# Node phase re-pipelined: PSUM bank assignment, half-block hand-offs, and the scale-and-shift buffers

A Trainium2 kernel in raw Bass, reviewed for correctness before it was run.

## The reference

~~~python
import numpy as np
import jax
import jax.numpy as jnp
def _softmax(x, axis=-1):
    return jax.nn.softmax(x, axis=axis)
def _gelu(x):
    return jax.nn.gelu(x, approximate=True)
def _silu(x):
    return jax.nn.silu(x)
def _sigmoid(x):
    return jax.nn.sigmoid(x)
def _layernorm(x, axis=-1, eps=1e-05):
    m = jnp.mean(x, axis=axis, keepdims=True)
    v = jnp.var(x, axis=axis, keepdims=True)
    return (x - m) / jnp.sqrt(v + eps)
def _scatter_add(tgt, idx, src, axis=0):
    return tgt.at[idx].add(src)
def _segment_sum(src, seg, n):
    return jax.ops.segment_sum(src, seg, n)
kernel_name = 'mk_gnn_preln_d1_gnn_r64_8986c4'
def setup_inputs(seed: int=0):
    np.random.seed(seed)
    _w = jnp.asarray
    def _rec_inputs():
        import jax
        import jax.numpy as jnp
        _gk = jax.random.key(seed)
        x = -8.776e-05 + 1 * jax.random.normal(jax.random.fold_in(_gk, 1), (50000, 128), jnp.float32)
        src = jax.random.randint(jax.random.fold_in(_gk, 2), (25000,), 0, 50000, jnp.int32)
        dst = jax.random.randint(jax.random.fold_in(_gk, 3), (25000,), 0, 50000, jnp.int32)
        _o = jnp.argsort(dst, stable=True)
        src = src[_o]
        dst = dst[_o]
        edge_type_4 = jax.random.randint(jax.random.fold_in(_gk, 12), (25000,), 0, 4, jnp.int32)
        node_type_3 = jax.random.randint(jax.random.fold_in(_gk, 13), (50000,), 0, 3, jnp.int32)
        return (x, src, dst, edge_type_4, node_type_3)
    x, src, dst, edge_type_4, node_type_3 = _rec_inputs()
    def _L0_gnn_setup():
        import jax, jax.numpy as jnp
        import numpy as np
        import math
        N, E, D, T, R, H = (625, 10000, 128, 3, 4, 8)
        DK = D // H
        def _hgt_forward(node_inp, node_type, edge_index, edge_type, Wk, bk, Wq, bq, Wv, bv, Wa, ba, rel_pri, rel_att, rel_msg, skip, ln_g, ln_b):
            n = node_inp.shape[0]
            out_dim = Wk.shape[2]
            n_heads, d_k = (rel_att.shape[1], rel_att.shape[2])
            sqrt_dk = math.sqrt(d_k)
            rng = jnp.arange(n)
            def type_proj(W, b):
                all_t = jnp.einsum('ni,tio->tno', node_inp, W) + b[:, None, :]
                return all_t[node_type, rng]
            k = type_proj(Wk, bk)
            q = type_proj(Wq, bq)
            v = type_proj(Wv, bv)
            src, dst = (edge_index[0], edge_index[1])
            q_e = q[dst].reshape(-1, n_heads, d_k)
            k_e = k[src].reshape(-1, n_heads, d_k)
            v_e = v[src].reshape(-1, n_heads, d_k)
            k_rot = jnp.zeros_like(k_e)
            msg = jnp.zeros_like(v_e)
            n_rel = rel_att.shape[0]
            for r in range(n_rel):
                m = (edge_type == r)[:, None, None]
                k_rot = k_rot + jnp.where(m, jnp.einsum('ehd,hdf->ehf', k_e, rel_att[r]), 0.0)
                msg = msg + jnp.where(m, jnp.einsum('ehd,hdf->ehf', v_e, rel_msg[r]), 0.0)
            att = (q_e * k_rot).sum(-1) * rel_pri[edge_type] / sqrt_dk
            seg_max = jax.ops.segment_max(att, dst, num_segments=n)
            seg_max = jnp.where(jnp.isfinite(seg_max), seg_max, 0.0)
            ex = jnp.exp(att - seg_max[dst])
            denom = jax.ops.segment_sum(ex, dst, num_segments=n)[dst] + 1e-16
            alpha = ex / denom
            out_e = (msg * alpha[:, :, None]).reshape(-1, out_dim)
            aggr = jax.ops.segment_sum(out_e, dst, num_segments=n)
            h = jax.nn.gelu(aggr, approximate=False)
            trans_all = jnp.einsum('no,top->tnp', h, Wa) + ba[:, None, :]
            trans = trans_all[node_type, rng]
            a = jax.nn.sigmoid(skip)[node_type][:, None]
            res = trans * a + node_inp * (1.0 - a)
            mu = res.mean(-1, keepdims=True)
            var = ((res - mu) ** 2).mean(-1, keepdims=True)
            normed = (res - mu) * jax.lax.rsqrt(var + 1e-05)
            return normed * ln_g[node_type] + ln_b[node_type]
        key = jax.random.key(seed)
        ks = jax.random.split(key, 16)
        glorot = lambda k, shape, fan: jax.random.normal(k, shape, jnp.float32) * math.sqrt(2.0 / fan)
        inp = {'node_inp': jax.random.normal(ks[0], (N, D), jnp.float32), 'node_type': jax.random.randint(ks[1], (N,), 0, T), 'edge_index': jax.random.randint(ks[2], (2, E), 0, N), 'edge_type': jax.random.randint(ks[3], (E,), 0, R), 'Wk': glorot(ks[4], (T, D, D), 2 * D), 'bk': jnp.zeros((T, D), jnp.float32), 'Wq': glorot(ks[5], (T, D, D), 2 * D), 'bq': jnp.zeros((T, D), jnp.float32), 'Wv': glorot(ks[6], (T, D, D), 2 * D), 'bv': jnp.zeros((T, D), jnp.float32), 'Wa': glorot(ks[7], (T, D, D), 2 * D), 'ba': jnp.zeros((T, D), jnp.float32), 'rel_pri': jnp.ones((R, H), jnp.float32), 'rel_att': glorot(ks[8], (R, H, DK, DK), 2 * DK), 'rel_msg': glorot(ks[9], (R, H, DK, DK), 2 * DK), 'skip': jnp.ones((T,), jnp.float32), 'ln_g': jnp.ones((T, D), jnp.float32), 'ln_b': jnp.zeros((T, D), jnp.float32)}
        return inp
    _L0_gnn_all = _L0_gnn_setup()
    _L0_gnn_in = {k: v for k, v in _L0_gnn_all.items() if k in ('Wk', 'bk', 'Wq', 'bq', 'Wv', 'bv', 'Wa', 'ba', 'rel_pri', 'rel_att', 'rel_msg', 'skip', 'ln_g', 'ln_b')}
    del _L0_gnn_all
    return {'x': x, 'src': src, 'dst': dst, 'edge_type_4': edge_type_4, 'node_type_3': node_type_3, 'L0_gnn_Wk': _L0_gnn_in['Wk'], 'L0_gnn_bk': _L0_gnn_in['bk'], 'L0_gnn_Wq': _L0_gnn_in['Wq'], 'L0_gnn_bq': _L0_gnn_in['bq'], 'L0_gnn_Wv': _L0_gnn_in['Wv'], 'L0_gnn_bv': _L0_gnn_in['bv'], 'L0_gnn_Wa': _L0_gnn_in['Wa'], 'L0_gnn_ba': _L0_gnn_in['ba'], 'L0_gnn_rel_pri': _L0_gnn_in['rel_pri'], 'L0_gnn_rel_att': _L0_gnn_in['rel_att'], 'L0_gnn_rel_msg': _L0_gnn_in['rel_msg'], 'L0_gnn_skip': _L0_gnn_in['skip'], 'L0_gnn_ln_g': _L0_gnn_in['ln_g'], 'L0_gnn_ln_b': _L0_gnn_in['ln_b']}
def reference(x, src, dst, edge_type_4, node_type_3, L0_gnn_Wk, L0_gnn_bk, L0_gnn_Wq, L0_gnn_bq, L0_gnn_Wv, L0_gnn_bv, L0_gnn_Wa, L0_gnn_ba, L0_gnn_rel_pri, L0_gnn_rel_att, L0_gnn_rel_msg, L0_gnn_skip, L0_gnn_ln_g, L0_gnn_ln_b):
    import jax
    import jax.numpy as jnp
    def _L0_gnn_ref(node_inp, node_type, edge_index, edge_type, Wk, bk, Wq, bq, Wv, bv, Wa, ba, rel_pri, rel_att, rel_msg, skip, ln_g, ln_b):
        import jax, jax.numpy as jnp
        import numpy as np
        import math
        N, E, D, T, R, H = (625, 10000, 128, 3, 4, 8)
        DK = D // H
        def _hgt_forward(node_inp, node_type, edge_index, edge_type, Wk, bk, Wq, bq, Wv, bv, Wa, ba, rel_pri, rel_att, rel_msg, skip, ln_g, ln_b):
            n = node_inp.shape[0]
            out_dim = Wk.shape[2]
            n_heads, d_k = (rel_att.shape[1], rel_att.shape[2])
            sqrt_dk = math.sqrt(d_k)
            rng = jnp.arange(n)
            def type_proj(W, b):
                all_t = jnp.einsum('ni,tio->tno', node_inp, W) + b[:, None, :]
                return all_t[node_type, rng]
            k = type_proj(Wk, bk)
            q = type_proj(Wq, bq)
            v = type_proj(Wv, bv)
            src, dst = (edge_index[0], edge_index[1])
            q_e = q[dst].reshape(-1, n_heads, d_k)
            k_e = k[src].reshape(-1, n_heads, d_k)
            v_e = v[src].reshape(-1, n_heads, d_k)
            k_rot = jnp.zeros_like(k_e)
            msg = jnp.zeros_like(v_e)
            n_rel = rel_att.shape[0]
            for r in range(n_rel):
                m = (edge_type == r)[:, None, None]
                k_rot = k_rot + jnp.where(m, jnp.einsum('ehd,hdf->ehf', k_e, rel_att[r]), 0.0)
                msg = msg + jnp.where(m, jnp.einsum('ehd,hdf->ehf', v_e, rel_msg[r]), 0.0)
            att = (q_e * k_rot).sum(-1) * rel_pri[edge_type] / sqrt_dk
            seg_max = jax.ops.segment_max(att, dst, num_segments=n)
            seg_max = jnp.where(jnp.isfinite(seg_max), seg_max, 0.0)
            ex = jnp.exp(att - seg_max[dst])
            denom = jax.ops.segment_sum(ex, dst, num_segments=n)[dst] + 1e-16
            alpha = ex / denom
            out_e = (msg * alpha[:, :, None]).reshape(-1, out_dim)
            aggr = jax.ops.segment_sum(out_e, dst, num_segments=n)
            h = jax.nn.gelu(aggr, approximate=False)
            trans_all = jnp.einsum('no,top->tnp', h, Wa) + ba[:, None, :]
            trans = trans_all[node_type, rng]
            a = jax.nn.sigmoid(skip)[node_type][:, None]
            res = trans * a + node_inp * (1.0 - a)
            mu = res.mean(-1, keepdims=True)
            var = ((res - mu) ** 2).mean(-1, keepdims=True)
            normed = (res - mu) * jax.lax.rsqrt(var + 1e-05)
            return normed * ln_g[node_type] + ln_b[node_type]
        return _hgt_forward(node_inp, node_type, edge_index, edge_type, Wk, bk, Wq, bq, Wv, bv, Wa, ba, rel_pri, rel_att, rel_msg, skip, ln_g, ln_b)
    edge_index = jnp.stack([src, dst])
    h = jnp.maximum(_layernorm(x, axis=-1), 0.0)
    x = x + _L0_gnn_ref(h, node_type_3, edge_index, edge_type_4, L0_gnn_Wk, L0_gnn_bk, L0_gnn_Wq, L0_gnn_bq, L0_gnn_Wv, L0_gnn_bv, L0_gnn_Wa, L0_gnn_ba, L0_gnn_rel_pri, L0_gnn_rel_att, L0_gnn_rel_msg, L0_gnn_skip, L0_gnn_ln_g, L0_gnn_ln_b)
    return x
_drawn_inputs = setup_inputs
def setup_inputs(seed=0):
    import zlib
    import numpy as np
    out = dict(_drawn_inputs(seed))
    spreads = {'L0_gnn_bk': (0.0, 0.8),
     'L0_gnn_bq': (0.0, 0.8),
     'L0_gnn_bv': (0.0, 0.1),
     'L0_gnn_ba': (0.0, 0.1),
     'L0_gnn_rel_pri': (1.0, 0.6),
     'L0_gnn_skip': (1.0, 0.2),
     'L0_gnn_ln_g': (1.0, 0.2),
     'L0_gnn_ln_b': (0.0, 0.1)}
    factors = {}
    for name, (base, spread) in spreads.items():
        noise = np.random.default_rng([zlib.crc32(name.encode()), seed]).standard_normal(out[name].shape)
        drawn = base * np.exp(spread * noise) if base else spread * noise
        out[name] = jnp.asarray(drawn.astype(out[name].dtype))
    for name, factor in factors.items():
        out[name] = (out[name] * factor).astype(out[name].dtype)
    return out
~~~

## The kernel before

This version passed the check below.

Parts that the change does not touch are left out, as marked.

~~~python
import math
import concourse.bass as bass
from concourse import mybir
from contextlib import ExitStack
F32 = mybir.dt.float32
BF16 = mybir.dt.bfloat16
I32 = mybir.dt.int32
ALU = mybir.AluOpType
ACT = mybir.ActivationFunctionType
P = 128
G = 4
W = P * G
LN_EPS = 1e-05
DEN_EPS = 1e-16
FAR = 1e30
SKIP_ROW = 1 << 16
TAB = 96
class Step:
    def __init__(self, first, ring, trip=0):
        self.first, self.ring, self.trip = first, ring, trip
        self.c = first + ring * trip
        self.slot = first % ring
# ... lines 23 to 25 left out
def gnn_layer(nc, x, src, dst, etype, ntype, Wk, bk, Wq, bq, Wv, bv, Wa, ba,
              rel_pri, rel_att, rel_msg, skip, ln_g, ln_b, table, out):
    N, D = x.shape
    E = src.shape[0]
    T = Wk.shape[0]
    R, H, DK, _ = rel_att.shape
    ROW = table.shape[1]
    assert D == P and H * DK == D
    C_TYPE, C_RSTD, C_BIAS, C_RSTD_KEEP, C_BIAS_KEEP = range(D, D + 5)
    assert ROW >= D + 5
    NG = 2 * G
    NW = P * NG
    NB = -(-N // NW)
    NC = -(-E // W)
    NT = NC * G
    E_LAST = E - (NC - 1) * W
    LO = min(NT, P)
    HI = NT - LO
    FULL = E // P
    REST = E - FULL * P
    RING = 4
    ctx = ExitStack()
    with ctx:
        def sb(name, shape, dt=F32):
            return ctx.enter_context(nc.sbuf_tensor(name, shape, dt))
        sems = {}
        def sem(name):
            if name not in sems:
                sems[name] = ctx.enter_context(nc.semaphore(name))
# ... lines 55 to 62 left out
        NTAB = 6
# ... lines 64 to 74 left out
        index = sb("index", [P, NC, 3, G], I32)
        arena = sb("arena", [P, NB * NG * TAB // 2])
        hot_n = arena[:].bitcast(BF16).rearrange("p (n t) -> p n t", t=TAB)
        carved = [0]
        def carve(n):
# ... lines 80 to 82 left out
            v = arena[:, k * W:(k + n) * W]
            return v if n == 1 else v.rearrange("p (n w) -> p n w", w=W)
        hsm, hdm = carve(T), carve(T)
        km, vm = carve(R), carve(R)
# ... lines 87 to 93 left out
        hd_keep = carve(1)
        rows = sb("rows", [P, RING * NG * ROW])
        xa = rows[:].rearrange("p (s g d) -> p s g d", s=RING, g=NG)
        xd = rows[:, 0:RING * G * ROW].rearrange("p (s g d) -> p s g d", s=RING, g=G)
        xs = rows[:, RING * G * ROW:(RING + 2) * G * ROW].rearrange("p (s g d) -> p s g d", s=2, g=G)
        done_rows = sb("done_rows", [P, 2 * NG * D])
        oa = done_rows[:].rearrange("p (s g d) -> p s g d", s=2, g=NG)
        oe = done_rows[:].rearrange("p (s g d) -> p s g d", s=RING, g=G)
        tab_r1, tab_r2 = (done_rows[0:TAB, k * NTAB * D:(k + 1) * NTAB * D].rearrange("p (n d) -> p n d", n=NTAB)
                          for k in range(2))
        nt_all = sb("nt_all", [P, NB * NG], I32)
        keep_n = sb("keep_n", [P, NB * NG])
        bst = sb("bst", [P, NG, 6])
        bst2 = sb("bst2", [P, NG, 6])
        mv1 = sb("mv1", [P, NG, 2])
        mv2 = sb("mv2", [P, NG, 2])
        sc1 = sb("sc1", [P, 2, NG])
        sc2 = sb("sc2", [P, 2, 4, NG])
        hc = sb("hc", [P, 2, NG, D])
        hot_t = sb("hot_t", [TAB, RING, 2, W], BF16)
        nm = sb("nm", [P, NG, D])
        yg = sb("yg", [P, G, D])
        rows_f = nm[:].rearrange("p g d -> p (g d)")[:, 0:6 * P].rearrange("p (a k e) -> p a k e", a=2, k=3)
        tab_hi, tab_mid = (hc[0:TAB, k].rearrange("p g d -> p (g d)")[:, 0:NTAB * D // 2].bitcast(BF16)
                           .rearrange("p (n d) -> p n d", n=NTAB) for k in range(2))
        tab_lo = yg[0:TAB].rearrange("p g d -> p (g d)")[:, 0:NTAB * D // 2].bitcast(BF16)\
            .rearrange("p (n d) -> p n d", n=NTAB)
        icur = sb("icur", [P, 2, 2, G], I32)
        scur = sb("scur", [P, RING, G], I32)
        hot_e = sb("hot_e", [P, 2, G, TAB], BF16)
        hs = sb("hs", [P, G, D])
        hd = sb("hd", [P, G, D])
        tyb_s = sb("tyb_s", [P, W], BF16)
        tyb_d = sb("tyb_d", [P, RING, W], BF16)
        etb = sb("etb", [P, 2, W], I32)
        dstb = sb("dstb", [P, 2, W + 1], I32)
        same = sb("same", [P, W])
        cut = sb("cut", [P, 2, W])
        top = sb("top", [P, W + 1])
        run = sb("run", [P, 2, W + 1])
        yge2 = sb("yge2", [P, 2, W])
        psum = [ctx.enter_context(nc.psum_tensor(f"bank{i}", [P, W], F32)) for i in range(8)]
        block = ctx.enter_context(nc.Block())
        def after(eng, name, value):
            if not isinstance(value, int) or value > 0:
                eng.wait_ge(sem(name), value)
        def hold(eng, name):
            eng.sem_inc(sem(name), 1)
        HEAD = 2 * RING
        def steps(eng, body, n, depth):
            trips = (n - 2 - HEAD) // RING
            for j in range(HEAD):
                body(Step(j, RING))
            with eng.Fori(0, trips) as i:
                for u in range(RING):
                    body(Step(HEAD + u, RING, i))
            for j in range(HEAD + trips * RING, n + depth):
                body(Step(j, RING))
        def node_steps(eng, body):
            steps(eng, body, NB, 2)
        def edge_steps(eng, body):
            steps(eng, body, NC, 3)
        def live(s, k, n):
            return not isinstance(s.c, int) or 0 <= s.c - k < n
        def flat(t):
            return t.rearrange("p g d -> p (g d)")
        TAB_A, TAB_G, TAB_B, TAB_K, TAB_V, TAB_Q = range(NTAB)
        @block.sync
        def _(sp):
            w = sem("weights_in")
            sp.wait_ge(sem("cleared"), 6)
            for k, (v, shift) in enumerate(((src, 0), (dst, 0), (dst, 1))):
                sp.dma_start(rows_i[0:LO, 0, k, :],
                             v[shift:shift + LO * P].rearrange("(t e) -> t e", e=P)).then_inc(sem("index_in"), 16)
                n = FULL - LO if REST or not shift else FULL - LO - 1
                sp.dma_start(rows_i[0:n, 1, k, :],
                             v[shift + LO * P:shift + (LO + n) * P].rearrange("(t e) -> t e", e=P))\
# ... lines 171 to 178 left out
            def load_x(base, s):
                sp.dma_start(xa[:, s.slot, :, 0:D], x[bass.ds(base, NW), :].rearrange("(p j) d -> p j d", j=NG))\
                    .then_inc(sem(f"x_in{s.slot}"), 16)
            ahead = 2
# ... lines 183 to 192 left out
            for h in range(H):
# ... lines 194 to 196 left out
                sp.dma_start(pri[hrows, :],
                             rel_pri[:, h:h + 1].rearrange("r a -> a r").to_broadcast([DK, R]),
                             allow_slow_non_contiguous=True).then_inc(w, 16)
            def store(name, rows_out, sbuf, base, slot):
                sp.dma_start(rows_out[bass.ds(base, NW), :].rearrange("(p j) d -> p j d", j=NG), sbuf)\
                    .then_inc(sem(f"{name}{slot}"), 16)
            def node_body(s):
                if live(s, 0, NB):
# ... lines 205 to 207 left out
                    if last:
                        q = s.back(1)
                        sp.wait_ge(sem(f"t_out{q.slot}"), 16 * (q.round + 1))
                    store("t_out", table, xa[:, s.slot], N - NW if last else s.c * NW, s.slot)
                if live(s, -ahead, NB):
# ... lines 213 to 216 left out
                if live(s, 2, NB):
# ... lines 218 to 220 left out
                    if last:
                        q = p.back(1)
                        sp.wait_ge(sem(f"o_out{q.slot % 2}"), 16 * len(range(q.slot % 2, q.c + 1, 2)))
                    store("o_out", out, oa[:, p.slot % 2], N - NW if last else p.c * NW, p.slot % 2)
            node_steps(sp, node_body)
            for slot in range(2):
                sp.wait_ge(sem(f"o_out{slot}"), 16 * len(range(slot, NB, 2)))
            for slot in range(RING):
                sp.wait_ge(sem(f"t_out{slot}"), 16 * len(range(slot, NB, RING)))
# ... lines 230 to 248 left out
        def _(pool):
            for t in (rows_i, tab, att_w, msg_w):
                pool.memset(t[:], 0 if t is not rows_i else -1).then_inc(sem("cleared"), 1)
            pool.memset(gate_row[:], 0.0).then_inc(sem("cleared"), 1)
            pool.memset(xa[:, :, :, D + 5:ROW], 0.0).then_inc(sem("cleared"), 1)
            pool.memset(minus_half[:], -0.5).then_inc(sem("const"), 1)
            pool.memset(one[:], 1.0).then_inc(sem("const"), 1)
# ... lines 256 to 268 left out
            pool.iota(type_of_row[:], pattern=[[0, P]], base=0, channel_multiplier=1,
                      allow_small_or_imprecise_dtypes=True).then_inc(sem("const"), 1)
            def linker(name, base):
                k = [0]
# ... lines 273 to 278 left out
            def norm1(s):
# ... lines 280 to 286 left out
                link(pool.tensor_scalar(col(C_BIAS), sc1[:, 1], -1.0, None, ALU.mult))
                pool.tensor_tensor(col(C_BIAS_KEEP), col(C_BIAS), keep, ALU.mult).then_inc(sem("n_sc1"), 1)
            def norm2(s, n, mv, sc, link, done):
                link(pool.tensor_scalar(sc[:, 0, 0:n], mv[:, 0:n, 1], LN_EPS, None, ALU.add))
                link(pool.tensor_tensor(sc[:, 1, 0:n], sc[:, 0, 0:n], minus_half[:, 0:n], ALU.pow))
                link(pool.tensor_tensor(sc[:, 2, 0:n], mv[:, 0:n, 0], sc[:, 1, 0:n], ALU.mult))
                pool.tensor_scalar(sc[:, 3, 0:n], sc[:, 2, 0:n], -1.0, None, ALU.mult).then_inc(sem(done), 1)
            pool.wait_ge(sem("keep_ready"), 1)
            def node_body(s):
# ... lines 296 to 327 left out
            def edge_body(s):
                n = s.back(-1)
                if live(s, 3, NC):
                    p = s.back(3)
                    after(pool, "e_mv2", p.c + 1)
                    hold(pool, "pool_turns")
                    norm2(p, G, mv2, sc2[:, p.slot % 2], linker("pool_e2", 3 * p.c), "e_sc2")
                if live(s, -1, NC):
                    gather_indices(n)
# ... lines 337 to 339 left out
                if live(s, 3, NC):
                    after(pool, f"scattered{p.slot}", 16 * G * p.round)
                    after(pool, "e_y2", p.c + 1)
                    hold(pool, "pool_turns")
                    pool.tensor_tensor(oe[:, p.slot], xd[:, p.slot, :, 0:D],
                                       yge2[:, p.slot % 2].rearrange("p (g d) -> p g d", g=G), ALU.add)\
                        .then_inc(sem("e_out"), 1)
                    pool.tensor_copy(scur[:, p.slot], index[:, p.c, 2, :] if isinstance(p.c, int) else
                                     index[:, bass.ds(p.c, 1), 2, :].rearrange("p a g -> p (a g)"))\
                        .then_inc(sem("scur_ready"), 1)
# ... lines 350 to 352 left out
                if live(s, -1, NC):
                    gathers(n, 1)
                if live(s, 3, NC):
                    for g in range(G):
                        pool.indirect_dma_start(
                            out=out, out_offset=bass.IndirectOffsetOnAxis(ap=scur[:, p.slot, g:g + 1], axis=0),
                            in_=oe[:, p.slot, g, :], in_offset=None, bounds_check=N - 1, oob_is_err=False)\
                            .then_inc(sem(f"scattered{p.slot}"), 16)
            edge_steps(pool, edge_body)
            for slot in range(RING):
                pool.wait_ge(sem(f"scattered{slot}"), 16 * G * len(range(slot, NC, RING)))
        @block.scalar
        def _(act):
            act.wait_ge(sem("weights_in"), W_LOADS)
            act.activation(gate[:, 1, :], gate[:, 0, :], ACT.Exp, scale=-1.0).then_inc(sem("gate_exp"), 1)
            act.activation(gate_row[:, 1:2], gate_row[:, 0:1], ACT.Exp, scale=-1.0).then_inc(sem("gate_exp"), 1)
            def node_body(s):
                if live(s, 0, NB):
                    after(act, f"x_in{s.slot}", 16 * (s.round + 1))
                    after(act, "n_sc1", s.c + 1)
                    after(act, "n_res", 2 * (s.c - 1))
                    for g in range(NG):
                        row = xa[:, s.slot, g]
                        ins = act.activation(hc[:, s.slot % 2, g], row[:, 0:D], ACT.Relu,
                                             bias=row[:, C_BIAS_KEEP:C_BIAS_KEEP + 1],
                                             scale=row[:, C_RSTD_KEEP:C_RSTD_KEEP + 1])
                    ins.then_inc(sem("n_hc"), 1)
                    after(act, "n_hot_ps", s.c + 1)
                    act.activation(hot_t[:, s.slot], psum[6][0:TAB, :].bitcast(BF16).rearrange("p (k e) -> p k e", k=2),
                                   ACT.Copy).then_inc(sem("n_hot"), 1)
                if live(s, 1, NB):
                    p = s.back(1)
                    after(act, "n_sc2", p.c + 1)
                    after(act, "n_res", 2 * (p.c + 1))
                    after(act, "n_y", 2 * p.c)
                    for g in range(NG):
                        ins = act.activation(nm[:, g], psum[g // G][:, g % G * P:(g % G + 1) * P], ACT.Identity,
                                             bias=sc2[:, p.slot % 2, 3, g:g + 1], scale=sc2[:, p.slot % 2, 1, g:g + 1])
                    ins.then_inc(sem("n_nm"), 1)
            node_steps(act, node_body)
            def edge_body(s):
                c, b, a, z = s, s.back(1), s.back(2), s.back(3)
                act.activation(one[:, 1:2], one[:, 0:1], ACT.Ln)
                if live(s, 0, NC):
                    after(act, f"g_s{c.slot}", 16 * G * (c.round + 1))
                    after(act, f"g_d{c.slot}", 16 * G * (c.round + 1))
                    after(act, "e_turned", c.c)
                    for g in range(G):
                        for to, row in ((hs, xs[:, c.slot % 2, g]), (hd, xd[:, c.slot, g])):
                            ins = act.activation(to[:, g], row[:, 0:D], ACT.Relu, bias=row[:, C_BIAS:C_BIAS + 1],
                                                 scale=row[:, C_RSTD:C_RSTD + 1])
                    ins.then_inc(sem("e_h"), 1)
                if live(s, 2, NC):
                    after(act, "e_te", a.c + 1)
                    act.activation(flat(ce), flat(te), ACT.Exp).then_inc(sem("e_ce"), 1)
                if live(s, 0, NC):
                    after(act, "e_turned", c.c + 1)
                    act.activation(hot_t[:, c.slot], psum[2][0:TAB, :].bitcast(BF16).rearrange("p (k e) -> p k e", k=2),
                                   ACT.Copy).then_inc(sem("e_hot"), 1)
                if live(s, 3, NC):
                    after(act, "e_sc2", z.c + 1)
                    after(act, "e_res", z.c + 1)
                    for g in range(G):
                        ins = act.activation(nme[:, g * D:(g + 1) * D], psum[6][:, g * P:(g + 1) * P], ACT.Identity,
                                             bias=sc2[:, z.slot % 2, 3, g:g + 1], scale=sc2[:, z.slot % 2, 1, g:g + 1])
                    ins.then_inc(sem("e_nm"), 1)
                if live(s, 1, NC):
                    after(act, "e_q", b.c + 1)
                    act.activation(qs, psum[5][:], ACT.Copy).then_inc(sem("e_qs"), 1)
                    after(act, "e_same", b.c + 1)
                    act.activation(cut[:, b.slot % 2], same[:], ACT.Copy, bias=-FAR, scale=FAR).then_inc(sem("e_cut"), 1)
                if live(s, 2, NC):
                    after(act, "e_den", a.c + 1)
                    act.activation(lnd, den, ACT.Ln).then_inc(sem("e_lnd"), 1)
                    after(act, "e_lnd", a.c + 1)
                    act.activation(inv0, lnd, ACT.Exp, scale=-1.0).then_inc(sem("e_inv0"), 1)
                if live(s, 0, NC):
                    after(act, "e_spread", 2 * (c.c + 1))
                    act.activation(tyb_s[:], psum[2][:], ACT.Copy).then_inc(sem("e_tyb"), 1)
                    act.activation(tyb_d[:, c.slot], psum[5][:], ACT.Copy).then_inc(sem("e_tyb"), 1)
                if live(s, 2, NC):
# ... lines 434 to 436 left out
                    for g in range(G):
                        row = xd[:, a.slot, g]
                        ins = act.activation(hd_keep[:, g * D:(g + 1) * D], row[:, 0:D], ACT.Relu,
                                             bias=row[:, C_BIAS_KEEP:C_BIAS_KEEP + 1],
                                             scale=row[:, C_RSTD_KEEP:C_RSTD_KEEP + 1])
                    ins.then_inc(sem("e_hc"), 1)
            edge_steps(act, edge_body)
        @block.tensor
        def _(pe):
            pe.wait_ge(sem("const"), 6)
            pe.wait_ge(sem("rows_ready"), 1)
            for k in range(3):
                pe.transpose(psum[k][:, 0:LO], rows_f[0:LO, 0, k, :], ident[0:LO, 0:LO])
                pe.transpose(psum[k][:, LO:NT], rows_f[0:HI, 1, k, :], ident[0:HI, 0:HI])\
                    .then_inc(sem("cols_ps"), 1)
            pe.wait_ge(sem("tables_ready"), 1)
            pe.wait_ge(sem("index_ready"), 3)
            pe.wait_ge(sem("hot_n_ready"), 1)
            def by_type(ps, hot, tab_row, start, stop):
                for g in range(G):
                    ins = pe.matmul(ps[:, g * P:(g + 1) * P], hot[:, g * P:(g + 1) * P], tab16[:, tab_row, :],
                                    start=start, stop=stop, skip_group_check=True)
                return ins
            def node_body(s):
                if live(s, 1, NB):
                    p = s.back(1)
                    after(pe, "n_hc", p.c + 1)
                    after(pe, "n_hot", p.c + 1)
                    after(pe, "n_nm", p.c)
                    for h in range(2):
                        pe.matmul(psum[h][:], ident[:], flat(hc[:, p.slot % 2, h * G:(h + 1) * G]),
                                  start=True, stop=False, skip_group_check=True)
                        by_type(psum[h], hot_t[:, p.slot, h], TAB_A, False, True).then_inc(sem("n_res"), 1)
                if live(s, 2, NB):
                    p = s.back(2)
                    for h in range(2):
                        after(pe, "n_y", 2 * p.c - 1 + h)
                        by_type(psum[2 + h], hot_t[:, p.slot, h], TAB_G, True, True).then_inc(sem("n_g"), 1)
                        after(pe, "n_out", 2 * p.c - 1 + h)
                        pe.matmul(psum[4 + h][:], ident[:], xa[:, p.slot, h * G:(h + 1) * G, 0:D],
                                  start=True, stop=False, skip_group_check=True)
                        by_type(psum[4 + h], hot_t[:, p.slot, h], TAB_B, False, True).then_inc(sem("n_xb"), 1)
                if live(s, 0, NB):
                    after(pe, "n_hot", s.c)
                    ps = psum[6][0:TAB, :].bitcast(BF16)
                    for g in range(NG):
                        ins = pe.transpose(ps[:, g * P:(g + 1) * P],
                                           hot_n[:, bass.ds(s.c * NG + g, 1), :].rearrange("p a t -> p (a t)"),
                                           ident16[:])
                    ins.then_inc(sem("n_hot_ps"), 1)
            node_steps(pe, node_body)
            pe.wait_ge(sem("n_out"), 2 * NB)
            def project(ps, weights, tab_row, rows_m, hot, s):
                for t in range(T):
                    pe.matmul(ps[:], weights[:, t], rows_m[:, t], start=(t == 0), stop=False)
                return pe.matmul(ps[:], tab16[:, tab_row, :], hot, start=False, stop=True)
            def edge_body(s):
                c, b, a, z = s, s.back(1), s.back(2), s.back(3)
                if live(s, 3, NC):
                    after(pe, "e_y", z.c)
                    by_type(psum[7], hot_t[:, z.slot, 1], TAB_G, True, True).then_inc(sem("e_g"), 1)
                if live(s, 1, NC):
                    after(pe, "e_hsm", b.c + 1)
                    after(pe, "e_prod", b.c)
                    project(psum[3], wk, TAB_K, hsm, hot_t[:, b.slot, 0], b).then_inc(sem("e_k"), 1)
                if live(s, 0, NC):
                    after(pe, "e_h", c.c + 1)
                    after(pe, "e_hsm", c.c)
                    after(pe, "e_hdm", c.c)
                    for g in range(G):
                        pe.transpose(psum[0][:, g * P:(g + 1) * P], hs[:, g], ident[:])
                        pe.transpose(psum[1][:, g * P:(g + 1) * P], hd[:, g], ident[:])
                    after(pe, "e_hot16", 2 * (c.c + 1))
                    after(pe, "e_tyb", 2 * c.c)
                    for k in range(2):
                        for g in range(G):
                            ins = pe.transpose(psum[2][0:TAB, :].bitcast(BF16)[:, k * W + g * P:k * W + (g + 1) * P],
                                               hot_e[:, k, g, :], ident16[:])
                    ins.then_inc(sem("e_turned"), 1)
                if live(s, 1, NC):
                    after(pe, "e_hdm", b.c + 1)
                    after(pe, "e_te", b.c)
                    project(psum[5], wq, TAB_Q, hdm, hot_t[:, b.slot, 1], b).then_inc(sem("e_q"), 1)
                if live(s, 0, NC):
                    after(pe, "e_hot", c.c + 1)
                    pe.matmul(psum[2][:], spread_type[:], hot_t[:, c.slot, 0], start=True, stop=True)\
                        .then_inc(sem("e_spread"), 1)
                if live(s, 1, NC):
                    after(pe, "e_pm", b.c)
                    project(psum[4], wv, TAB_V, hsm, hot_t[:, b.slot, 0], b).then_inc(sem("e_v"), 1)
                if live(s, 3, NC):
                    after(pe, "e_nm", z.c + 1)
                    by_type(psum[6], hot_t[:, z.slot, 1], TAB_B, True, True).then_inc(sem("e_b"), 1)
                if live(s, 0, NC):
                    after(pe, "e_qs", c.c)
                    pe.matmul(psum[5][:], spread_type[:], hot_t[:, c.slot, 1], start=True, stop=True)\
                        .then_inc(sem("e_spread"), 1)
                if live(s, 1, NC):
# ... lines 535 to 543 left out
                    after(pe, "e_tyb", 2 * (min(b.c + 2, NC) if isinstance(b.c, int) else b.c + 2))
                    pe.matmul(psum[5][:], head_ones[:], prod, start=True, stop=True).then_inc(sem("e_att"), 1)
                if live(s, 2, NC):
                    after(pe, "e_hc", a.c + 1)
# ... lines 548 to 550 left out
                    for t in range(T):
                        for g in range(G):
                            pe.matmul(psum[6][:, g * P:(g + 1) * P], gm[:, t, g * P:(g + 1) * P], wa[:, t],
                                      start=False, stop=False, skip_group_check=True)
                    by_type(psum[6], hot_t[:, a.slot, 1], TAB_A, False, True).then_inc(sem("e_res"), 1)
            edge_steps(pe, edge_body)
        @block.vector
        def _(dve):
# ... lines 559 to 582 left out
            for k in range(2):
                dve.tensor_scalar(index[:, :, k, :], cols_f[:, k, :].rearrange("p (c g) -> p c g", g=G),
                                  0.0, None, ALU.max).then_inc(sem("index_ready"), 1)
            link(dve.tensor_tensor(last_of_run[:], cols_f[:, 1, :], cols_f[:, 2, :], ALU.is_equal))
            dve.scalar_tensor_tensor(index[:, :, 2, :], last_of_run[:].rearrange("p (c g) -> p c g", g=G),
                                     float(SKIP_ROW), cols_f[:, 1, :].rearrange("p (c g) -> p c g", g=G),
                                     ALU.mult, ALU.add).then_inc(sem("index_ready"), 1)
            dve.wait_ge(sem("gate_exp"), 2)
            link(dve.tensor_scalar(gate[:, 1, :], gate[:, 1, :], 1.0, None, ALU.add))
            link(dve.reciprocal(gate[:, 2, :], gate[:, 1, :]))
            link(dve.tensor_scalar(gate[:, 3, :], gate[:, 2, :], -1.0, 1.0, ALU.mult, ALU.add))
            link(dve.tensor_scalar(gate_row[:, 1:2], gate_row[:, 1:2], 1.0, None, ALU.add))
            link(dve.reciprocal(gate_row[:, 2:3], gate_row[:, 1:2]))
            v = hot_n.rearrange("p n (k c) -> p n k c", c=32)
            dve.wait_ge(sem("hot_n_ready"), 1)
            link(dve.tensor_scalar(keep_n[:], v[:, :, 0, 0], gate[:, 3, 0:1], None, ALU.mult))
            link(dve.scalar_tensor_tensor(keep_n[:], v[:, :, 0, 1], gate[:, 3, 1:2], keep_n[:], ALU.mult, ALU.add))
            dve.scalar_tensor_tensor(keep_n[:], v[:, :, 0, 2], gate[:, 3, 2:3], keep_n[:], ALU.mult, ALU.add)\
                .then_inc(sem("keep_ready"), 1)
            dve.wait_ge(sem("weights_in"), W_LOADS)
            dve.wait_ge(sem("cols_ps"), 3)
            link(dve.tensor_scalar(tab[:, TAB_A, :], tab[:, TAB_A, :], gate_row[:, 2:3], None, ALU.mult))
            link(dve.tensor_copy(tab_hi, tab[:]))
            link(dve.tensor_tensor(tab_r1, tab[:], tab_hi, ALU.subtract))
            link(dve.tensor_copy(tab_mid, tab_r1))
            link(dve.tensor_tensor(tab_r2, tab_r1, tab_mid, ALU.subtract))
            link(dve.tensor_copy(tab_lo, tab_r2))
            for part, t in enumerate((tab_hi, tab_mid, tab_lo)):
                part_rows = slice(32 * part, 32 * part + 32)
                dve.tensor_copy(tab16[part_rows], t[part_rows])
            dve.wait_ge(sem("const"), 6)
            dve.scalar_tensor_tensor(spread_type[:], type_of_row[:], float(T - 1), type_of_row[:],
                                     ALU.is_le, ALU.mult)
            for r in range(R):
                dve.tensor_scalar(att_w[:, r], att_w[:, r], pri[:, r:r + 1], 1.0 / math.sqrt(DK),
                                  ALU.mult, ALU.mult)
            for t in range(T):
                ins = dve.tensor_scalar(wa[:, t], wa[:, t], gate[:, 2, t:t + 1], None, ALU.mult)
            ins.then_inc(sem("tables_ready"), 1)
            dve.wait_ge(sem("tables_ready"), 1)
            def stats(rows_of, n, b, mv, name, count):
                for g in range(n):
                    ins = dve.bn_stats(b[:, g], rows_of(g))
                ins.then_inc(sem(name + "_parts"), 1)
                after(dve, name + "_parts", count + 1)
                hold(dve, "dve_turns")
                for g in range(n):
                    ins = dve.bn_aggr(mv[:, g], b[:, g])
                ins.then_inc(sem(name), 1)
            def node_body(s):
                if live(s, 0, NB):
                    after(dve, f"x_in{s.slot}", 16 * (s.round + 1))
                    after(dve, "n_sc1", s.c)
                    dve.tensor_copy(xa[:, s.slot, :, C_TYPE], nt_all[:, bass.ds(s.c * NG, NG)]).then_inc(sem("n_type"), 1)
                    stats(lambda g: xa[:, s.slot, g, 0:D], NG, bst, mv1, "n_mv1", s.c)
                if live(s, 1, NB):
                    p = s.back(1)
                    after(dve, "n_res", 2 * (p.c + 1))
                    after(dve, "n_sc2", p.c)
                    stats(lambda g: psum[g // G][:, g % G * P:(g % G + 1) * P], NG, bst2, mv2, "n_mv2", p.c)
                if live(s, 2, NB):
                    p = s.back(2)
                    after(dve, "n_nm", p.c + 1)
                    after(dve, f"o_out{p.slot % 2}", 16 * (2 * p.round + p.slot // 2))
                    for h in range(2):
                        after(dve, "n_g", 2 * p.c + h + 1)
                        after(dve, "n_out", 2 * p.c + h)
                        dve.tensor_tensor(flat(yg[:]), flat(nm[:, h * G:(h + 1) * G]), psum[2 + h][:], ALU.mult)\
                            .then_inc(sem("n_y"), 1)
                        after(dve, "n_y", 2 * p.c + h + 1)
                        after(dve, "n_xb", 2 * p.c + h + 1)
                        dve.tensor_tensor(flat(oa[:, p.slot % 2, h * G:(h + 1) * G]), flat(yg[:]), psum[4 + h][:],
                                          ALU.add).then_inc(sem("n_out"), 1)
            node_steps(dve, node_body)
            def mask(out_ap, types, value, rows_in):
                return dve.scalar_tensor_tensor(out_ap, types, float(value), rows_in, ALU.is_equal, ALU.mult)
            def edge_body(s):
                c, b, a, z = s, s.back(1), s.back(2), s.back(3)
                if live(s, 2, NC):
                    dve.tensor_copy(top[:, 0:1], top[:, W:W + 1]).then_inc(sem("e_top0"), 1)
                    after(dve, "e_top0", a.c + 1)
                    after(dve, "e_cut", a.c + 1)
                    after(dve, "e_att", a.c + 1)
                    at = a.slot % 2
                    dve.tensor_tensor_scan(top[:, 1:W + 1], cut[:, at], psum[5][:], top[:, 0:1],
                                           ALU.add, ALU.max).then_inc(sem("e_top"), 1)
                    after(dve, "e_top", a.c + 1)
                    dve.tensor_tensor(from_left, top[:, 0:W], cut[:, at], ALU.add).then_inc(sem("e_left"), 1)
                    dve.tensor_tensor(te[:, 1], psum[5][:], top[:, 1:W + 1], ALU.subtract)
                    after(dve, "e_left", a.c + 1)
                    dve.tensor_tensor(te[:, 0], from_left, top[:, 1:W + 1], ALU.subtract).then_inc(sem("e_te"), 1)
                if live(s, 0, NC):
                    after(dve, f"g_s{c.slot}", 16 * G * (c.round + 1))
                    after(dve, f"g_d{c.slot}", 16 * G * (c.round + 1))
                    for k, r in enumerate((xs[:, c.slot % 2], xd[:, c.slot])):
                        one_hot(hot_e[:, k], r[:, :, C_TYPE], G).then_inc(sem("e_hot16"), 1)
                if live(s, 3, NC):
                    after(dve, "e_res", z.c + 1)
                    stats(lambda g: psum[6][:, g * P:(g + 1) * P], G, bst2, mv2, "e_mv2", z.c)
                if live(s, 1, NC):
                    after(dve, f"e_in{b.slot}", 32 * (b.round + 1))
                    after(dve, "e_cut", b.c)
                    dve.tensor_tensor(same[:], dstb[:, b.slot % 2, 1:W + 1], dstb[:, b.slot % 2, 0:W],
# ... lines 686 to 690 left out
                if live(s, 2, NC):
                    dve.tensor_copy(run[:, :, 0:1], run[:, :, W:W + 1]).then_inc(sem("e_run0"), 1)
                    after(dve, "e_ce", a.c + 1)
                    after(dve, "e_msg", a.c + 1)
                    dve.tensor_tensor(pm, psum[4][:], ce[:, 1], ALU.mult).then_inc(sem("e_pm"), 1)
                    after(dve, "e_run0", a.c + 1)
                    dve.tensor_tensor_scan(run[:, 1, 1:W + 1], ce[:, 0], ce[:, 1], run[:, 1, 0:1],
                                           ALU.mult, ALU.add).then_inc(sem("e_wsum"), 1)
                    after(dve, "e_wsum", a.c + 1)
                    dve.tensor_scalar(den, run[:, 1, 1:W + 1], DEN_EPS, None, ALU.add).then_inc(sem("e_den"), 1)
                    after(dve, "e_pm", a.c + 1)
                    dve.tensor_tensor_scan(run[:, 0, 1:W + 1], ce[:, 0], pm, run[:, 0, 0:1],
                                           ALU.mult, ALU.add).then_inc(sem("e_run"), 1)
                if live(s, 3, NC):
                    after(dve, "e_nm", z.c + 1)
                    after(dve, "e_g", z.c + 1)
                    dve.tensor_tensor(yge, nme, psum[7][:], ALU.mult).then_inc(sem("e_y"), 1)
                    after(dve, "e_y", z.c + 1)
                    after(dve, "e_b", z.c + 1)
                    after(dve, "e_out", z.c - 1)
                    dve.tensor_tensor(yge2[:, z.slot % 2], yge, psum[6][:], ALU.add).then_inc(sem("e_y2"), 1)
                if live(s, 2, NC):
                    after(dve, "e_inv0", a.c + 1)
                    dve.tensor_tensor(nt1, den, inv0, ALU.mult).then_inc(sem("e_nt"), 1)
                    after(dve, "e_nt", 2 * a.c + 1)
                    dve.scalar_tensor_tensor(nt2, nt1, 2.0, inv0, ALU.subtract, ALU.mult).then_inc(sem("e_nt"), 1)
                    after(dve, "e_nt", 2 * a.c + 2)
                    after(dve, "e_run", a.c + 1)
# ... lines 719 to 732 left out
                if live(s, 1, NC):
                    after(dve, "e_rot", b.c + 1)
                    after(dve, "e_qs", b.c + 1)
                    dve.tensor_tensor(prod, psum[3][:], qs, ALU.mult).then_inc(sem("e_prod"), 1)
                if live(s, 2, NC):
                    after(dve, "e_ge", a.c + 1)
# ... lines 739 to 747 left out
TABLE_ROW = 136
W_LOADS = 16 * (4 + 1 + 3 * 7 + 3 * 8)
_INS = ["x", "src", "dst", "edge_type_4", "node_type_3"] + [
    "L0_gnn_" + n for n in ("Wk", "bk", "Wq", "bq", "Wv", "bv", "Wa", "ba", "rel_pri", "rel_att",
                            "rel_msg", "skip", "ln_g", "ln_b")]
def kernel(**inputs):
# ... lines 754 to 758 left out
    for name in _INS:
        a = np.ascontiguousarray(inputs[name])
        arrays["in_" + name] = a
        args.append(nc.dram_tensor("in_" + name, a.shape, mybir.dt.from_np(a.dtype), kind="ExternalInput").ap())
    shape = inputs["x"].shape
    args.append(nc.dram_tensor("out_x", shape, F32, kind="ExternalOutput").ap())
    table = nc.dram_tensor("node_table", (shape[0], TABLE_ROW), F32, kind="Internal").ap()
# ... lines 766 to 769 left out
~~~

## The change

The change loosens the node loop so that TensorE, ScalarE and VectorE overlap more. The residual result of consecutive blocks alternates between two pairs of PSUM banks, so a block's residual matmuls no longer wait for the previous block to be normalised. ScalarE hands over `hc` and VectorE starts its statistics half a block at a time. The gain multiply is done in place in `nm`, which frees `yg`, and `tab_lo` moves into `nm` during setup.

~~~diff
--- before.py
+++ after.py
@@ -111,13 +111,12 @@
         sc2 = sb("sc2", [P, 2, 4, NG])
         hc = sb("hc", [P, 2, NG, D])
         hot_t = sb("hot_t", [TAB, RING, 2, W], BF16)
         nm = sb("nm", [P, NG, D])
-        yg = sb("yg", [P, G, D])
         rows_f = nm[:].rearrange("p g d -> p (g d)")[:, 0:6 * P].rearrange("p (a k e) -> p a k e", a=2, k=3)
         tab_hi, tab_mid = (hc[0:TAB, k].rearrange("p g d -> p (g d)")[:, 0:NTAB * D // 2].bitcast(BF16)
                            .rearrange("p (n d) -> p n d", n=NTAB) for k in range(2))
-        tab_lo = yg[0:TAB].rearrange("p g d -> p (g d)")[:, 0:NTAB * D // 2].bitcast(BF16)\
+        tab_lo = nm[0:TAB].rearrange("p g d -> p (g d)")[:, 0:NTAB * D // 2].bitcast(BF16)\
             .rearrange("p (n d) -> p n d", n=NTAB)
         icur = sb("icur", [P, 2, 2, G], I32)
         scur = sb("scur", [P, RING, G], I32)
         hot_e = sb("hot_e", [P, 2, G, TAB], BF16)
@@ -132,8 +131,9 @@
         top = sb("top", [P, W + 1])
         run = sb("run", [P, 2, W + 1])
         yge2 = sb("yge2", [P, 2, W])
         psum = [ctx.enter_context(nc.psum_tensor(f"bank{i}", [P, W], F32)) for i in range(8)]
+        RES_BANKS = ((psum[0], psum[1]), (psum[4], psum[5]))
         block = ctx.enter_context(nc.Block())
         def after(eng, name, value):
             if not isinstance(value, int) or value > 0:
                 eng.wait_ge(sem(name), value)
@@ -370,24 +370,26 @@
                 if live(s, 0, NB):
                     after(act, f"x_in{s.slot}", 16 * (s.round + 1))
                     after(act, "n_sc1", s.c + 1)
                     after(act, "n_res", 2 * (s.c - 1))
-                    for g in range(NG):
-                        row = xa[:, s.slot, g]
-                        ins = act.activation(hc[:, s.slot % 2, g], row[:, 0:D], ACT.Relu,
-                                             bias=row[:, C_BIAS_KEEP:C_BIAS_KEEP + 1],
-                                             scale=row[:, C_RSTD_KEEP:C_RSTD_KEEP + 1])
-                    ins.then_inc(sem("n_hc"), 1)
+                    for h in range(2):
+                        for g in range(h * G, (h + 1) * G):
+                            row = xa[:, s.slot, g]
+                            ins = act.activation(hc[:, s.slot % 2, g], row[:, 0:D], ACT.Relu,
+                                                 bias=row[:, C_BIAS_KEEP:C_BIAS_KEEP + 1],
+                                                 scale=row[:, C_RSTD_KEEP:C_RSTD_KEEP + 1])
+                        ins.then_inc(sem("n_hc"), 1)
                     after(act, "n_hot_ps", s.c + 1)
                     act.activation(hot_t[:, s.slot], psum[6][0:TAB, :].bitcast(BF16).rearrange("p (k e) -> p k e", k=2),
                                    ACT.Copy).then_inc(sem("n_hot"), 1)
                 if live(s, 1, NB):
                     p = s.back(1)
                     after(act, "n_sc2", p.c + 1)
                     after(act, "n_res", 2 * (p.c + 1))
-                    after(act, "n_y", 2 * p.c)
+                    after(act, "n_out", 2 * p.c)
+                    res = RES_BANKS[p.slot % 2]
                     for g in range(NG):
-                        ins = act.activation(nm[:, g], psum[g // G][:, g % G * P:(g % G + 1) * P], ACT.Identity,
+                        ins = act.activation(nm[:, g], res[g // G][:, g % G * P:(g % G + 1) * P], ACT.Identity,
                                              bias=sc2[:, p.slot % 2, 3, g:g + 1], scale=sc2[:, p.slot % 2, 1, g:g + 1])
                     ins.then_inc(sem("n_nm"), 1)
             node_steps(act, node_body)
             def edge_body(s):
@@ -459,24 +461,26 @@
                 return ins
             def node_body(s):
                 if live(s, 1, NB):
                     p = s.back(1)
-                    after(pe, "n_hc", p.c + 1)
                     after(pe, "n_hot", p.c + 1)
-                    after(pe, "n_nm", p.c)
-                    for h in range(2):
-                        pe.matmul(psum[h][:], ident[:], flat(hc[:, p.slot % 2, h * G:(h + 1) * G]),
+                    after(pe, "n_nm", p.c - 1)
+                    for h, res in enumerate(RES_BANKS[p.slot % 2]):
+                        after(pe, "n_hc", 2 * p.c + h + 1)
+                        pe.matmul(res[:], ident[:], flat(hc[:, p.slot % 2, h * G:(h + 1) * G]),
                                   start=True, stop=False, skip_group_check=True)
-                        by_type(psum[h], hot_t[:, p.slot, h], TAB_A, False, True).then_inc(sem("n_res"), 1)
+                        by_type(res, hot_t[:, p.slot, h], TAB_A, False, True).then_inc(sem("n_res"), 1)
                 if live(s, 2, NB):
                     p = s.back(2)
+                    after(pe, "n_out", 2 * p.c)
                     for h in range(2):
-                        after(pe, "n_y", 2 * p.c - 1 + h)
                         by_type(psum[2 + h], hot_t[:, p.slot, h], TAB_G, True, True).then_inc(sem("n_g"), 1)
-                        after(pe, "n_out", 2 * p.c - 1 + h)
-                        pe.matmul(psum[4 + h][:], ident[:], xa[:, p.slot, h * G:(h + 1) * G, 0:D],
+                    for h, bank in enumerate((7, 2)):
+                        if h:
+                            after(pe, "n_y", 2 * p.c + 1)
+                        pe.matmul(psum[bank][:], ident[:], xa[:, p.slot, h * G:(h + 1) * G, 0:D],
                                   start=True, stop=False, skip_group_check=True)
-                        by_type(psum[4 + h], hot_t[:, p.slot, h], TAB_B, False, True).then_inc(sem("n_xb"), 1)
+                        by_type(psum[bank], hot_t[:, p.slot, h], TAB_B, False, True).then_inc(sem("n_xb"), 1)
                 if live(s, 0, NB):
                     after(pe, "n_hot", s.c)
                     ps = psum[6][0:TAB, :].bitcast(BF16)
                     for g in range(NG):
@@ -619,10 +623,12 @@
             for t in range(T):
                 ins = dve.tensor_scalar(wa[:, t], wa[:, t], gate[:, 2, t:t + 1], None, ALU.mult)
             ins.then_inc(sem("tables_ready"), 1)
             dve.wait_ge(sem("tables_ready"), 1)
-            def stats(rows_of, n, b, mv, name, count):
+            def stats(rows_of, n, b, mv, name, count, ready=None):
                 for g in range(n):
+                    if ready:
+                        ready(g)
                     ins = dve.bn_stats(b[:, g], rows_of(g))
                 ins.then_inc(sem(name + "_parts"), 1)
                 after(dve, name + "_parts", count + 1)
                 hold(dve, "dve_turns")
@@ -636,23 +642,24 @@
                     dve.tensor_copy(xa[:, s.slot, :, C_TYPE], nt_all[:, bass.ds(s.c * NG, NG)]).then_inc(sem("n_type"), 1)
                     stats(lambda g: xa[:, s.slot, g, 0:D], NG, bst, mv1, "n_mv1", s.c)
                 if live(s, 1, NB):
                     p = s.back(1)
-                    after(dve, "n_res", 2 * (p.c + 1))
                     after(dve, "n_sc2", p.c)
-                    stats(lambda g: psum[g // G][:, g % G * P:(g % G + 1) * P], NG, bst2, mv2, "n_mv2", p.c)
+                    res = RES_BANKS[p.slot % 2]
+                    stats(lambda g: res[g // G][:, g % G * P:(g % G + 1) * P], NG, bst2, mv2, "n_mv2", p.c,
+                          lambda g: after(dve, "n_res", 2 * p.c + g // G + 1) if g % G == 0 else None)
                 if live(s, 2, NB):
                     p = s.back(2)
                     after(dve, "n_nm", p.c + 1)
-                    after(dve, f"o_out{p.slot % 2}", 16 * (2 * p.round + p.slot // 2))
+                    halves = [flat(nm[:, h * G:(h + 1) * G]) for h in range(2)]
                     for h in range(2):
                         after(dve, "n_g", 2 * p.c + h + 1)
-                        after(dve, "n_out", 2 * p.c + h)
-                        dve.tensor_tensor(flat(yg[:]), flat(nm[:, h * G:(h + 1) * G]), psum[2 + h][:], ALU.mult)\
-                            .then_inc(sem("n_y"), 1)
+                        dve.tensor_tensor(halves[h], halves[h], psum[2 + h][:], ALU.mult).then_inc(sem("n_y"), 1)
+                    after(dve, f"o_out{p.slot % 2}", 16 * (2 * p.round + p.slot // 2))
+                    for h, bank in enumerate((7, 2)):
                         after(dve, "n_y", 2 * p.c + h + 1)
                         after(dve, "n_xb", 2 * p.c + h + 1)
-                        dve.tensor_tensor(flat(oa[:, p.slot % 2, h * G:(h + 1) * G]), flat(yg[:]), psum[4 + h][:],
+                        dve.tensor_tensor(flat(oa[:, p.slot % 2, h * G:(h + 1) * G]), halves[h], psum[bank][:],
                                           ALU.add).then_inc(sem("n_out"), 1)
             node_steps(dve, node_body)
             def mask(out_ap, types, value, rows_in):
                 return dve.scalar_tensor_tensor(out_ap, types, float(value), rows_in, ALU.is_equal, ALU.mult)
~~~

## The check

The check is the build for the chip, then a run in the instruction-level simulator with its race detector on. The run must end, and the outputs must be finite and agree with the reference within bounds. The ways it can end:

A. it passes
B. a data race: two accesses to the same memory (SBUF, PSUM or DRAM) that nothing orders, a PSUM bank conflict among them
C. a semaphore race: a wait that different increments can meet, or an increment or clear that is not ordered with a wait and can change what the wait sees
D. deadlock or hang: instructions wait on each other for ever, whether the build finds the cycle, the simulator stops, or the run times out
E. NaN or inf turns up in an output or on the way
F. wrong values: finite, but they differ from the reference by more than the check allows
G. a read of memory that was never written or still holds another tile's data, or an access out of bounds
H. the build refuses the kernel: no space, an operand or instruction that the hardware rules do not allow, or a check of the builder such as low-precision accumulation
I. the chip stops the program with an error

## The review, before the run

Sizes: N = 50000 and NW = 1024, so NB = 49. Step c runs stage 0 of block c, stage 1 of block c-1 and stage 2 of block c-2. With HEAD = 8 there are 9 trips of 4, then a tail of steps 44 to 50. RING is 4, so `p.slot % 2` is the block's parity inside the loop too.

**Residual banks (0,1)/(4,5).** Block p overwrites the banks of block p-2. PE waits `after(pe, "n_nm", p.c - 1)`, which means blocks 0..p-2 are normalised. ScalarE's normalise waited on `n_sc2`, which follows `n_mv2`, so VectorE's `bn_stats` on those banks is also finished. ScalarE and VectorE never share a bank at once, for the same reason. Banks 4 and 5 have no other node-phase user now.

**Bank 2, used twice per block.** This deserves the least trust.
- The gain matmul for half 0 writes it after `n_out >= 2p`, when all adds of earlier blocks are done.
- VectorE's first multiply reads it after `n_g >= 2p+1`.
- The second shift matmul overwrites it after `n_y >= 2p+1`, exactly that multiply's increment.
- The second add reads it after `n_xb >= 2p+2`, and the next block waits for `n_out >= 2(p+1)`.

Banks 3 and 7 are covered by that same `n_out` wait. The identity matmul has `start=True` over the whole bank and `by_type` then accumulates, so the written-bits are right. Bank 6 is unchanged.

**Deadlock.** PE step c now waits on VectorE in the same step, for `n_y >= 2(c-2)+1`.
- That multiply needs `n_g`, issued earlier in PE step c.
- It needs `n_nm >= c-1` from ScalarE step c-1, which needs `n_out >= 2(c-2)` from VectorE step c-1.
- It needs VectorE's stage 1 of step c, fed by `n_res` from PE stage 1, which precedes stage 2.
- VectorE stage 0 needs `x_in` and Pool results of step c-1.

ScalarE's `n_hot_ps >= c+1` depends on PE finishing step c, which needs only ScalarE step c-1. Every edge points back, so there is no cycle. The first and last blocks follow the same counts; non-positive waits are skipped.

**`n_hc`.** ScalarE now gives two increments per block and PE waits `2 * p.c + h + 1`. Each half is complete at its increment because the engine runs in order. Reuse of an `hc` slot by block c waits `n_res >= 2(c-1)`, so block c-2 has been read. No shown line waits on the old count. A stale wait in an omitted line is the remaining doubt; table stores and x reloads more naturally depend on `n_sc1`, `t_out` and `n_xb`, whose per-block counts are unchanged.

**`nm` in place.** ScalarE writes block p after `n_out >= 2p`, correctly moved from `n_y`, since the adds now read `nm`. VectorE multiplies after `n_nm`, and each add waits `n_y >= 2p+h+1`. That wait is needed: the Trainium skill's VectorE page says that engine's drain does not make a same-engine read-after-write safe. Each VectorE instruction has one PSUM input.

**`oa`.** The `o_out` wait moved below the multiplies but still precedes both adds, which write `oa`.

**`tab_lo` over `rows_f`.** Both occupy the first columns of `nm`. PE reads `rows_f` only in the transposes that raise `cols_ps`, and VectorE waits `cols_ps >= 3` before the table work. ScalarE's first write of `nm` follows `tables_ready` through `n_mv2` and `n_sc2`. The 384 columns fit in 1024.

**Statistics.** `ready(g)` waits at g = 0 and g = 4 for `n_res` 2p+1 and 2p+2, matching `res[g // G]`. Reuse of `mv2` and `bst2` is still guarded by `n_sc2 >= p`. The edge call omits `ready` and gets None.

**Edge entry.** PE waits `n_out >= 2 * NB` = 98, after every node read of PSUM, so edge use of all eight banks is safe.

**Numerics, build.** The same arithmetic runs on the same operands. SBUF use shrinks and the shapes agree. All shown uses of `yg` are gone.

Chances: A 91%, B 3%, C 1%, D 2%, E 0.5%, F 1%, G 0.5%, H 1%, I 0%.

Forecast: A

## The result

The version passed the check.

## Which parts matter

Each of these was run through the same check:

- the change without its part at lines 387 to 478 (from `after(act, "n_y", 2 * p.c)`) of the kernel before: read memory that it had not written, or went out of bounds ("RuntimeError: Attempt to read data for psum tensor bank4 (id: 5) accessed memory that's uninitialized")

## Why

The pass rests on three engines agreeing on which PSUM bank holds which block, and on waits whose counts follow the new assignment.

**Bank agreement.** PE writes `RES_BANKS[p.slot % 2]`. VectorE's statistics and ScalarE's normalise read it through `res = RES_BANKS[p.slot % 2]`. HEAD is 8 and RING is 4, both even, so slot parity is block parity in the head, the loop and the tail.

The run with a part left out tests this. Counted from the hunk headers, its lines run from ScalarE's normalise to the end of PE's stage 2. That version keeps VectorE's new bank choice but restores the old PE code, which puts every residual in `psum[h]` and uses `psum[4 + h]` for the shift result.

VectorE's statistics for block 1 then read bank 4 once `n_res` reaches 3, which is after the first half of block 1's residual. In PE's order, bank 4 is first written in stage 2 of block 0, and that follows both halves of block 1's residual in the same step. VectorE's wait does not cover that write, so the read met memory not yet written. The message names `bank4`, and in the node phase of that version only odd blocks' statistics read it.

**Reuse of a residual pair.** PE waits `after(pe, "n_nm", p.c - 1)`, so block p-2, the last user of the pair, is normalised. The normalise waited for `n_sc2`, which follows the statistics, so both readers are done. The same weaker wait with a single pair would let PE overwrite block p-1 before ScalarE had read it (not run).

**Bank 2 within a block.** It holds gain half 0, then shift half 1. `after(pe, "n_y", 2 * p.c + 1)` waits for exactly the multiply that reads the gain. Without it PE could write bank 2 under VectorE's read (not run). The next block's gain waits for `after(pe, "n_out", 2 * p.c)`, so both adds of all earlier blocks are finished. That wait covers banks 3 and 7 as well.

**`nm` changed in place.** The adds now read `nm`, so ScalarE's wait had to move from `n_y` to `after(act, "n_out", 2 * p.c)`. With the old wait, ScalarE could refill `nm` after the multiplies while the adds still read it (not run alone). Between multiply and add on VectorE, `after(dve, "n_y", 2 * p.c + h + 1)` orders the read after the write.

**Half hand-offs.** `n_hc` rises twice per block and PE waits `2 * p.c + h + 1`. `n_res` already rose twice per block, and the statistics wait for 2p+1 at g = 0 and 2p+2 at g = 4.

**No cycle.** In step c, PE's stage 2 waits for a VectorE multiply of block c-2. That multiply needs gain matmuls that stand earlier in the same PE stage, and a normalise that ScalarE does in step c-1. The VectorE stage before it needs PE's stage 1, which stands above stage 2. Each of these edges leads to earlier code.

**`tab_lo` over `rows_f`.** VectorE's `wait_ge(sem("cols_ps"), 3)` stands before the table work, so PE has finished its transposes of `rows_f`.

**What the evidence does not settle.** The partial run takes out bank choice and several waits together, and stopped at its first error. It shows that the parts must agree on banks. It does not show which single wait is necessary. Nothing shown gives a time.

## On a chip

The simulator pass shows neither the speed gained nor behaviour under real engine timing. The Trainium skill's PSUM page says that two engines on one bank and quadrant at once raise a collision error on the chip, with wrong data possible; by the node-phase code shown, semaphore waits keep PE, ScalarE and VectorE apart on each bank. No chip run is shown.

## The review in hindsight

The forecast was right. The deciding step was listing the uses of bank 2 in order and matching each hand-over to a number: `n_out >= 2p`, `n_g >= 2p+1`, `n_y >= 2p+1`, `n_xb >= 2p+2`. It did the same for the alternating residual pairs, checking both readers of a pair and not only ScalarE. It also saw why ScalarE's `nm` wait had to move from `n_y` to `n_out`.

It placed the least trust in bank 2. The one partial run instead stopped at bank 4, where VectorE's bank choice no longer matched PE's. The review had covered that in its first items, by noting that slot parity is block parity and that banks 4 and 5 have no other node-phase user.

One point on the half hand-offs is thinner than it could be. The review checks the `n_hc` counts, but PE first waits `after(pe, "n_hot", p.c + 1)`, and ScalarE issues that copy after both `hc` halves. So the finer `n_hc` wait can hardly let PE start early. This bears on speed and not on correctness.

## What to carry to other kernels

When PSUM banks are reassigned in a pipelined loop, change the writer and every reader together and check that all pick the bank by the same index. The partial run above, with VectorE on the new banks and PE on the old ones, read a bank not yet written.
When an intermediate result is put in place, move the refill wait from the first consumer's semaphore to the last reader's. For a bank used twice in one iteration, write out each use and find the increment of every reader that closes it.
